# A change to a kernel

A Trainium2 kernel in raw Bass. Each change is traced through the code before it is run; then its result is given, and at the end why.

## The inputs

From the reference program:

~~~python
kernel_name = 'mk_xattn_ffn_d1_seqx_r8_f7d8eb'
~~~

The reference program's inputs, by name, type and shape:

~~~text
x: float32 [32, 56, 128]
ctx_1024: float32 [32, 1500, 128]
mask_BxSxS2_bf1: bool [32, 56, 1500]
L0_xattn_Wk: float32 [128, 128]
L0_xattn_bk: float32 [128]
L0_xattn_Wq: float32 [128, 128]
L0_xattn_bq: float32 [128]
L0_xattn_Wv: float32 [128, 128]
L0_xattn_bv: float32 [128]
L0_xattn_Wo: float32 [128, 128]
L0_xattn_bo: float32 [128]
L0_ffn_gate_w: float32 [128, 8]
L0_ffn_gate_b: float32 [8]
L0_ffn_w1: float32 [8, 128, 512]
L0_ffn_b1: float32 [8, 512]
L0_ffn_w2: float32 [8, 512, 128]
L0_ffn_b2: float32 [8, 128]
~~~

## The kernel

This version passes the check below. Parts that the changes do not touch are left out, as marked.

~~~python
from contextlib import ExitStack
import numpy as np
import concourse.bass as bass
from concourse import mybir
B, S, S2, D = 32, 56, 1500, 128
H, HD = 16, 8
E, FF, TOP_K = 8, 512, 2
CAP = int(1.25 * B * S / E)
SLOT_TILES, SLOT_TILE = 3, 96
SLOTS = SLOT_TILE * SLOT_TILES
PAD = 64
PAIRS = B // 2
GP = 2
GROUPS = PAIRS // GP
GT = GP * 2 * PAD
# ... lines 16 to 22 stand in the diff
REC = D + E + 2
RECS = 3
N_DST = TOP_K * PAIRS * 128
FAR = 8192.0
GONE = -1.0e30
CHUNKS = [(n, 4) for n in range(0, PAIRS, 4)]
KQ = 4
KCH = 25
N_KCH = S2 // KQ // KCH
# ... lines 32 to 38 stand in the diff
SCALE = float(1.0 / np.sqrt(np.float32(HD)))
# ... lines 40 to 46 stand in the diff
def post_order():
    uses = [("kept", 0), ("mean", 0)]
    for g in range(1, GROUPS + 3):
        for kind, t in (("mix", 2 * (g - 2) + 1), ("gate", g - 3), ("wo", g - 2), ("rank", g - 3), ("mix", 2 * (g - 1))):
            if 0 <= t < (PAIRS if kind == "mix" else GROUPS):
                uses.append((kind, t))
    return {use: i for i, use in enumerate(uses)}
RING, POST = act_order(), post_order()
def wait(eng, sem, value):
    if value <= 0:
        return
    eng.wait_ge(sem, value)
def hold(eng, passed):
    eng.sem_inc(passed, 1)
def build(nc, x, ctx_t, ctx, mask, wqk, wvo, consts_b, w1, b1, w2, b2, out):
    f32, bf16, i32, u8 = mybir.dt.float32, mybir.dt.bfloat16, mybir.dt.int32, mybir.dt.uint8
    ALU, ACT, X = mybir.AluOpType, mybir.ActivationFunctionType, mybir.AxisListType.X
    add, sub, mult = ALU.add, ALU.subtract, ALU.mult
    with ExitStack() as stack:
        def sb(name, shape, dt=f32):
            return stack.enter_context(nc.sbuf_tensor(name, shape, dt))
        def sem(name):
            return stack.enter_context(nc.semaphore(name))
        def dram(name, shape, dt=f32):
            return nc.dram_tensor(name, shape, dt, kind="Internal").ap()
        slots_d = dram("slots_d", (E * SLOTS, REC))
        choice_d = dram("choice_d", (N_DST, D))
        sums_d = dram("sums_d", (KQ * B, D))
        ident = sb("ident", [128, 128])
        warm = sb("warm", [128, 512], bf16)
        cb = sb("cb", [128, CB], bf16)
        ident_b, before, valid = cb[:, 0:128], cb[:, CB_BEFORE:CB_BEFORE + 128], cb[:, CB_VALID:CB_VALID + 128]
# ... lines 79 to 87 stand in the diff
        bo_s = wvo_s[:, WVO_BO:WVO]
        b1_s = sb("b1_s", [128, E, FC])
        b2_s = sb("b2_s", [128, E, D])
        xs = sb("xs", [128, PAIRS, D])
        x2 = sb("x2", [128, PAIRS, D])
        ctxT = sb("ctxT", [128, B, 2, PAD])
        m8 = sb("m8", [128, PAIRS, S], u8)
        mc = sb("mc", [128, PAIRS, S], bf16)
        some = sb("some", [128, PAIRS], bf16)
        bias = sb("bias", [128, PAIRS, PAD], bf16)
# ... lines 98 to 101 left out
        quarter = sb("quarter", [B, KQ, D])
        mean = sb("mean", [B, D])
        stat1, mv1 = sb("stat1", [128, GP, 6]), [sb(f"mv1_{i}", [128, GP, 2]) for i in range(2)]
        ve1, rs1, nb1 = (sb(n, [128, GP]) for n in ("ve1", "rs1", "nb1"))
# ... lines 106 to 113 stand in the diff
        probsT = [sb(f"probsT{p}", [128, HP, 128]) for p in range(GP)]
        rden = sb("rden", [128, GP, H])
        y = sb("y", [128, GP, D])
        yT = sb("yT", [128, GT])
# ... lines 118 to 120 left out
        xn2T = sb("xn2T", [128, GT])
# ... lines 122 to 127 left out
        earlier = sb("earlier", [128, E], bf16)
# ... lines 129 to 132 left out
        w1_s = sb("w1_s", [128, E, FF])
        w2_s = sb("w2_s", [128, E, FC, D])
# ... lines 135 to 141 left out
        zeros = sb("zeros", [128, E * SLOTS // 128, REC])
        chosen = sb("chosen", [128, TOP_K, PAIRS, D])
        score_p = stack.enter_context(nc.psum_tensor("score_p", [128, 2, 512], f32))
        bank = [score_p[:, i, :] for i in range(2)]
        bank += [stack.enter_context(nc.psum_tensor(f"bank{i}", [128, 512], f32)) for i in range(2, 8)]
        score_b, probT_b, ring_b, post_b = bank[0:2], bank[2:4], bank[4:6], bank[6:8]
        x_in = [sem(f"x_in{i}") for i in range(3)]
        ctx_in = [sem(f"ctx_in{i}") for i in range(3)]
        wqk_in, mask_in, wvo_in, wb_in, consts_in = (sem(n) for n in ("wqk_in", "mask_in", "wvo_in", "wb_in", "consts_in"))
        mean_done, meanT_ev, slow_dma, slow_step = (sem(n) for n in ("mean_done", "meanT_ev", "slow_dma", "slow_step"))
        slots_cleared, choices_cleared, zeros_done, empties_done = (
            sem(n) for n in ("slots_cleared", "choices_cleared", "zeros_done", "empties_done"))
        passed = {n: sem(f"passed_{n}") for n in ("dve", "pool", "act")}
        const_step, warm_done, one_done, bias_step, bias_done, bias_late, bias_gone, probs_clear, vals_clear = (
# ... lines 156 to 168 stand in the diff
        top_d, onehot_d, gap_d, ratio_d, weigh_step, weigh_d, taken_d, earlier_d, place, slot_d, token_d, lower_d = (
            sem(n) for n in ("top_d", "onehot_d", "gap_d", "ratio_d", "weigh_step", "weigh_d", "taken_d", "earlier_d", "place",
                             "slot_d", "token_d", "lower_d"))
        disp_out = [sem(f"disp_out{i}") for i in range(RECS)]
        w1_in, w2_in = sem("w1_in"), sem("w2_in")
        xg_in = [sem(f"xg_in{e}") for e in range(E)]
        xgT_d, xgT_ev, up_d, hid_a, hid_v = (sem(n) for n in ("xgT_d", "xgT_ev", "up_d", "hid_a", "hid_v"))
        down_d, b2w_d, upper_d, dst_d, ow_d = (sem(n) for n in ("down_d", "b2w_d", "upper_d", "dst_d", "ow_d"))
        comb_out = [sem(f"comb_out{i}") for i in range(2)]
        lower_in = sem("lower_in")
        upper_in = [sem(f"upper_in{c}") for c in range(len(CHUNKS))]
        lower_add, out_d, out_out = (sem(n) for n in ("lower_add", "out_d", "out_out"))
        block = stack.enter_context(nc.Block())
        slots_v = slots_d.rearrange("(e t p) r -> e p t r", t=SLOT_TILES, p=SLOT_TILE)
        choice_v = choice_d.rearrange("(k p n) d -> p k n d", k=TOP_K, p=128)
        w1v = w1.rearrange("e d f -> d e f")
        w2v = w2.rearrange("e (f p) d -> p e f d", p=128)
        def ring(kind, t):
            return ring_b[RING[kind, t] % 2]
        def filled(kind, t):
            return RING[kind, t] + 1
        def post(kind, t):
            return post_b[POST[kind, t] % 2]
        def posted(kind, t):
# ... lines 193 to 200 stand in the diff
            return bank[6 + e % 2][0:SLOT_TILE, D * t:D * (t + 1)]
        def load_upper(eng, c):
            n, size = CHUNKS[c]
            eng.dma_start(chosen[:, 1, n:n + size], choice_v[:, 1, n:n + size]).then_inc(upper_in[c], 16)
# ... lines 205 to 209 left out
        def _(sp):
            sp.dma_start(xs[:, 0:GP, :], x[:, 0:GP, :]).then_inc(x_in[0], 16)
            sp.dma_start(ctxT[:, 0:2 * GP], ctx_t[:, 0:2 * GP]).then_inc(ctx_in[0], 16)
            sp.dma_start(xs[:, GP:2 * GP, :], x[:, GP:2 * GP, :]).then_inc(x_in[1], 16)
# ... lines 214 to 230 stand in the diff
            for e in range(E):
                sp.dma_start(xg[:, e], slots_v[e]).then_inc(xg_in[e], 16)
            sp.wait_ge(comb_out[0], 16 * SLOT_TILES * 4)
            sp.wait_ge(comb_out[1], 16 * SLOT_TILES * 3)
            sp.dma_start(chosen[:, 0], choice_v[:, 0]).then_inc(lower_in, 16)
            sp.wait_ge(comb_out[1], 16 * SLOT_TILES * 4)
            for c in (0, 2):
                load_upper(sp, c)
            for c in (0, 2):
                store(sp, c)
            sp.wait_ge(out_out, 16 * len(CHUNKS))
            sp.wait_ge(slots_cleared, 16)
            sp.wait_ge(choices_cleared, 16 * TOP_K)
        @block.gpsimd
        def _(pool):
            gp = nc.gpsimd
# ... lines 247 to 285 left out
            def add_tokens(t):
                wait(pool, disp_out[t % RECS], 16 * TOP_K * GP * (t // RECS))
                gp.tensor_copy(rec[t % RECS][:, :, TOKEN], token[:, GP * t:GP * (t + 1)]).then_inc(token_d, 1)
            def power2(t):
                pool.wait_ge(ve2_d, t + 1)
                wait(pool, xn2_d, GP * t)
                gp.tensor_tensor(rs2[:], ve2[:], minus_half[:], ALU.pow).then_inc(rs2_d, 1)
# ... lines 293 to 311 left out
            def scatter(t):
                pool.wait_ge(xn2_d, GP * (t + 1))
                pool.wait_ge(lower_d, t + 1)
                pool.wait_ge(token_d, t + 1)
                pool.wait_ge(weigh_d, t + 1)
                pool.wait_ge(slot_d, t + 1)
                hold(pool, passed["pool"])
                if t == 0:
                    pool.wait_ge(slots_cleared, 16)
                for p in range(GP):
                    for k in range(TOP_K):
                        gp.indirect_dma_start(
                            out=slots_d, out_offset=bass.IndirectOffsetOnAxis(ap=slot_i[t % 2][:, k, p:p + 1], axis=0),
                            in_=rec[t % RECS][:, p, :], in_offset=None, bounds_check=E * SLOTS - 1,
                            oob_is_err=False).then_inc(disp_out[t % RECS], 16)
# ... lines 327 to 333 stand in the diff
            means()
            power1(2)
            gp.memset(zeros[:], 0.0).then_inc(zeros_done, 1)
            pool.wait_ge(zeros_done, 1)
            gp.memset(zeros[:, :, TOKEN], FAR).then_inc(empties_done, 1)
            pool.wait_ge(wvo_in, 16)
# ... lines 340 to 354 stand in the diff
                    for t in range(3 * g, min(3 * g + 3, GROUPS)):
                        add_bo(t)
            def send(e, i):
                if e == 0:
                    pool.wait_ge(choices_cleared, 16 * TOP_K)
# ... lines 360 to 370 left out
        def _(act):
            sc = nc.scalar
# ... lines 373 to 377 left out
            sc.activation(rows_kept[:], one_row[0:1, 0:1], ACT.Exp).then_inc(table_in, 1)
            def normalise(t):
                act.wait_ge(nb1_d, t + 1)
                if t:
                    act.wait_ge(ring_d, filled("norm", t - 1))
                for p in range(GP):
                    sc.activation(xn[:, p, :], xs[:, GP * t + p, :], ACT.Identity, bias=nb1[:, p:p + 1],
                                  scale=rs1[:, p:p + 1]).then_inc(xn_d, 1)
            def empty_queries(kind, t):
                act.wait_ge(ring_d, filled(kind, t))
                wait(act, score_d, GP * (t - 1))
# ... lines 389 to 403 stand in the diff
            def empty_norm(t):
                act.wait_ge(ring_d, filled("norm", t))
                if t:
                    act.wait_ge(ring_d, filled("qk" if t > 1 else "q", t - 1))
                sc.activation(xnT[:], ring("norm", t)[:, 0:GT], ACT.Copy).then_inc(ring_ev, 1)
            def empty_v(t):
                if t == 0:
                    act.wait_ge(vals_clear, 3)
                act.wait_ge(ring_d, filled("v", t))
                if t >= 2:
                    act.wait_ge(post_d, posted("mix", GP * (t - 1) - 1))
                for j in range(2):
                    half = slice(PAD * j, PAD * (j + 1))
                    last = sc.activation(vals[t % 2][half, :, :, (HD + 1) * j:(HD + 1) * j + HD],
# ... lines 418 to 420 left out
            def empty_y(t):
                act.wait_ge(ring_d, filled("y", t))
                if t:
                    act.wait_ge(post_d, posted("wo", t - 1))
                sc.activation(yT[:], ring("y", t)[:, 0:GT], ACT.Identity, bias=bv_s).then_inc(ring_ev, 1)
            def empty_moe(t):
                act.wait_ge(ring_d, filled("moe", t))
                if t:
                    act.wait_ge(post_d, posted("gate", t - 1))
                sc.activation(xn2T[:], ring("moe", t)[:, 0:GT], ACT.Copy).then_inc(ring_ev, 1)
            def exponential(n):
                if not 0 <= n < PAIRS:
                    return
                act.wait_ge(sub_d, n + 1)
                heads = probs[n % GP][:, :, 0:KEYS]
                sc.activation(heads, heads, ACT.Exp).then_inc(exp_d, 1)
            def evacuate(u):
                if not 0 <= u < UNITS:
                    return
                n, i = u // 2, u % 2
                act.wait_ge(probT_d, u + 1)
                if n >= 2:
                    act.wait_ge(post_d, posted("mix", n - 2))
                sc.activation(probsT[n % GP][:, 4 * i:4 * i + 4, :].rearrange("a h q -> a (h q)"), probT_b[i][:],
                              ACT.Copy).then_inc(probT_ev, 1)
            def ratios(t):
# ... lines 447 to 505 stand in the diff
                sc.activation(xgT[i][:], bank[4 + i][:, 0:SLOTS], ACT.Copy).then_inc(xgT_ev, 1)
                for f in (0, 2):
                    act.wait_ge(up_d, FC * e + f + 1)
                    sc.activation(hid[i][:, f, :], bank[f][:, 0:SLOTS], ACT.Relu, bias=b1_s[:, e, f:f + 1])\
# ... lines 510 to 518 left out
        def _(dve):
# ... lines 520 to 528 left out
            def statistics1(t):
                dve.wait_ge(tile_in(x_in, t), 16)
                hold(dve, passed["dve"])
                stats(GP * t, xs, stat1, mv1[t % 2], stat1_d, mv1_d, GP * t)
                wait(dve, rs1_d, t)
                ve.tensor_scalar(ve1[:], mv1[t % 2][:, :, 1], 1e-5, None, add).then_inc(ve1_d, 1)
            def shift1(t):
                dve.wait_ge(rs1_d, t + 1)
                wait(dve, xn_d, GP * t)
                ve.scalar_tensor_tensor(nb1[:], mv1[t % 2][:, :, 0], -1.0, rs1[:], mult, mult).then_inc(nb1_d, 1)
# ... lines 539 to 544 left out
            def softmax(n):
                if not 0 <= n < PAIRS:
                    return
                p = n % GP
                heads = score_p[:].rearrange("q i (h k) -> q (i h) k", k=PAD)[:, :, 0:KEYS]
                dve.wait_ge(score_d, n + 1)
                ve.reduce_max(row_max[:, p, :], heads, X).then_inc(max_d, 1)
                wait(dve, probT_d, 2 * n - 2)
                dve.wait_ge(max_d, n + 1)
                ve.tensor_tensor(probs[p][:, :, 0:KEYS], heads, row_max[:, p, :].unsqueeze(2).broadcast_to([128, H, KEYS]),
                                 sub).then_inc(sub_d, 1)
            def divide(n):
                t, p = n // GP, n % GP
                dve.wait_ge(post_d, posted("mix", n))
                heads = post("mix", n)[:, 0:HP * VW].rearrange("q (h d) -> q h d", d=HD + 1)
                ve.reciprocal(rden[:, p, :], heads[:, :, HD]).then_inc(rden_d, 1)
                dve.wait_ge(rden_d, n + 1)
                if t:
                    dve.wait_ge(ring_d, filled("y", t - 1))
                ve.tensor_tensor(y[:, p, :].rearrange("q (h d) -> q h d", d=HD), heads[:, :, 0:HD],
                                 rden[:, p, :].unsqueeze(2).broadcast_to([128, H, HD]), mult).then_inc(post_read, 1)
            def residual(t):
                dve.wait_ge(xbo_d, t + 1)
# ... lines 568 to 573 stand in the diff
                wait(dve, rs2_d, t)
                ve.tensor_scalar(ve2[:], mv2[t % 2][:, :, 1], 1e-5, None, add).then_inc(ve2_d, 1)
            def records(t):
                dve.wait_ge(rs2_d, t + 1)
                wait(dve, disp_out[t % RECS], 16 * TOP_K * GP * (t // RECS))
                hold(dve, passed["dve"])
                for p in range(GP):
                    ve.tensor_scalar(rec[t % RECS][:, p, 0:D], x2[:, GP * t + p, :], mv2[t % 2][:, p, 0:1], rs2[:, p:p + 1],
                                     sub, mult).then_inc(xn2_d, 1)
            def choose(t):
                gates = post("gate", t)
                dve.wait_ge(post_d, posted("gate", t))
# ... lines 586 to 590 left out
                for p in range(GP):
                    last = ve.max_index(top_i[:, p, :], top[:, p, :], gates[:, E * p:E * (p + 1)])
# ... lines 593 to 604 left out
            def slots(t):
# ... lines 606 to 615 left out
                if t >= 2:
                    dve.wait_ge(disp_out[(t - 2) % RECS], 16 * TOP_K * GP * ((t - 2) // RECS + 1))
                with nc.allow_low_precision(reason="slots are whole numbers, summed in float32"):
                    ve.reduce_sum(slot_i[t % 2][:], slot_k[:], X).then_inc(slot_d, 1)
            def mean_column(batches, last):
                dve.wait_ge(post_d, posted("mean", 0))
                n = batches.stop - batches.start
                step = ve.tensor_copy(ctxT[:, batches, :, S], post("mean", 0)[:, batches].unsqueeze(2).broadcast_to([128, n, 2]))
                step.then_inc(meanT_ev, 1)
                if last:
                    dve.wait_ge(meanT_ev, 2)
                    dve.sem_inc(post_read, 1)
# ... lines 628 to 634 stand in the diff
            for i in range(2):
                ve.memset(vals[i][0:PAD, :, :, HD], 1.0)
                last = ve.memset(vals[i][PAD:128, :, :, VW - 1], 1.0)
            last.then_inc(vals_clear, 1)
# ... lines 639 to 644 stand in the diff
            keep(slice(0, GP), 0)
# ... lines 646 to 654 stand in the diff
            ve.tensor_scalar(bias[:, GP:, S], some[:, GP:], GONE, None, mult).then_inc(bias_gone, 1)
            shift1(1)
            softmax(0)
            dve.wait_ge(post_d, posted("kept", 0))
            ve.reduce_sum(rows_kept[:], post("kept", 0)[0:1, 0:PAIRS], X).then_inc(post_read, 1)
            dve.wait_ge(post_read, posted("kept", 0))
            ve.tensor_scalar(all_gone[:], rows_kept[:], B * S - 0.5, None, ALU.is_lt).then_inc(flag_done, 1)
            statistics1(2)
            shift1(2)
            dve.wait_ge(ctx_in[0], 16)
            dve.wait_ge(ctx_in[1], 16)
            mean_column(slice(0, 4 * GP), False)
            statistics1(3)
            softmax(1)
            shift1(3)
# ... lines 670 to 694 stand in the diff
                    ve.tensor_scalar(hid[i][:, f, :], bank[f][:, 0:SLOTS], b1_s[:, e, f:f + 1], 0.0, add, ALU.max)\
                        .then_inc(hid_v, 1)
                dve.wait_ge(xg_in[e], 16)
                wait(dve, comb_out[i], 16 * SLOT_TILES * (e // 2))
                ve.tensor_scalar(upper[:], xg[:, e, :, LOWER], e - 0.5, float(PAIRS * 128), ALU.is_lt, mult)\
# ... lines 700 to 702 left out
                wait(dve, ow_d, SLOT_TILES * e)
# ... lines 704 to 724 left out
        def _(pe):
# ... lines 726 to 739 left out
            def norm(t):
# ... lines 741 to 748 left out
            def project(t):
                pe.wait_ge(ring_ev, filled("norm", t))
                to = take_ring("qk", t)
                project_queries(to)
                project_keys(to, t, GT).then_inc(ring_d, 1)
            def values(t):
                if t == 0:
                    pe.wait_ge(wvo_in, 16)
                pe.wait_ge(meanT_ev, 1 if t < 2 else 2)
                to = take_ring("v", t)
                for b in range(2 * GP):
                    last = mm(to[:, D * b:D * (b + 1)], ctxT[:, 2 * GP * t + b].rearrange("c j k -> c (j k)"),
                              wvo_s[:, 0:D], start=True, stop=True)
# ... lines 762 to 799 stand in the diff
                    return
                p, i = u // 2 % GP, u % 2
                if u == 0:
                    pe.wait_ge(probs_clear, GP)
                pe.wait_ge(exp_d, u // 2 + 1)
                wait(pe, probT_ev, u - 1)
                for h in range(4):
                    hp = 4 * i + h
                    last = tr(probT_b[i][:, 128 * h:128 * (h + 1)],
                              probs[p][:, 2 * hp:2 * hp + 2, :].rearrange("q h k -> q (h k)"), ident[:])
                last.then_inc(probT_d, 1)
            def mix(n):
# ... lines 812 to 817 left out
                for hp in range(HP):
                    for j in range(2):
                        last = mm(to[PAD * j:PAD * (j + 1), VW * hp:VW * (hp + 1)],
# ... lines 821 to 823 left out
            def turn_y(t):
                pe.wait_ge(post_read, posted("mix", GP * t + 1))
                transposes(take_ring("y", t), y).then_inc(ring_d, 1)
            def turn_moe(t):
                pe.wait_ge(xn2_d, GP * (t + 1))
                transposes(take_ring("moe", t), rec[t % RECS]).then_inc(ring_d, 1)
            def output(t):
                pe.wait_ge(ring_ev, filled("y", t))
                to = take_post("wo", t)
                for p in range(GP):
                    last = mm(to[:, 128 * p:128 * (p + 1)], yT[:, 128 * p:128 * (p + 1)], wvo_s[:, D:2 * D],
                              start=True, stop=True)
                last.then_inc(post_d, 1)
            def gate(t):
                pe.wait_ge(ring_ev, filled("moe", t))
                to = take_post("gate", t)
                mm(to[:, 0:GP * E], one_row[:], wvo_s[0:1, WVO_GB:WVO_GB + GP * E], start=True, stop=False,
                   skip_group_check=True)
                for p in range(GP):
                    last = mm(to[:, E * p:E * (p + 1)], xn2T[:, 128 * p:128 * (p + 1)],
                              wvo_s[:, WVO_GATE:WVO_GATE + E], start=False, stop=True, skip_group_check=True)
                last.then_inc(post_d, 1)
            def ranks(t):
# ... lines 847 to 852 left out
                mm(to, valid, earlier[:].unsqueeze(1).broadcast_to([128, GP, E]), start=False, stop=True,
                   skip_group_check=True).then_inc(post_d, 1)
            pe.wait_ge(warm_done, 1)
            keep_warm(WARM_START)
            pe.wait_ge(wqk_in, 16)
            project_keys(take_ring("k", 0), 0, 0).then_inc(ring_d, 1)
            pe.wait_ge(ident_done, 1)
# ... lines 860 to 906 stand in the diff
                for t in range(SLOT_TILES):
                    last = tr(bank[4 + i][:, SLOT_TILE * t:SLOT_TILE * (t + 1)], xg[:, e, t, 0:D],
                              ident[0:SLOT_TILE, 0:SLOT_TILE])
                last.then_inc(xgT_d, 1)
            def expert(e, i):
                if e == 0:
                    pe.wait_ge(w1_in, 16)
                pe.wait_ge(xgT_ev, e + 1)
                wait(pe, hid_a, 2 * e)
                wait(pe, hid_v, 2 * e)
# ... lines 917 to 924 left out
                if e < E - 1:
                    for f in range(FC):
                        pe.wait_ge(hid_v if f % 2 else hid_a, 2 * e + 1 + f // 2)
                        for t in range(SLOT_TILES):
                            last = mm(down(e, t), hid[i][:, f, SLOT_TILE * t:SLOT_TILE * (t + 1)], w2_s[:, e, f, :],
# ... lines 930 to 932 left out
                else:
                    for t in range(SLOT_TILES):
                        for f in range(FC):
                            if t == 0:
                                pe.wait_ge(hid_v if f % 2 else hid_a, 2 * e + 1 + f // 2)
                            last = mm(down(e, t), hid[i][:, f, SLOT_TILE * t:SLOT_TILE * (t + 1)], w2_s[:, e, f, :],
# ... lines 939 to 944 left out
def kernel(x, ctx_1024, mask_BxSxS2_bf1, L0_xattn_Wk, L0_xattn_bk, L0_xattn_Wq, L0_xattn_bq, L0_xattn_Wv,
# ... lines 946 to 949 left out
    def by_pair(a):
        a = np.asarray(a)
        padded = np.zeros((B, PAD, a.shape[2]), a.dtype)
        padded[:, 0:S] = a
        return padded.reshape(PAIRS, 2, PAD, a.shape[2]).transpose(1, 2, 0, 3).reshape(2 * PAD, PAIRS, a.shape[2])
    ctx_1024 = np.asarray(ctx_1024)
    ctx_t = np.zeros((D, B, 2, PAD), ctx_1024.dtype)
    ctx_t[:, :, :, 0:S] = ctx_1024[:, 0:S].transpose(2, 0, 1)[:, :, None]
    p, c = np.arange(128)[:, None], np.arange(128)[None, :]
    row_ok = p % PAD < S
# ... lines 960 to 966 stand in the diff
                          np.broadcast_to(np.tile(np.asarray(L0_ffn_gate_b), GP), (128, GP * E)),
                          np.broadcast_to(np.asarray(L0_xattn_bo), (128, D))], 1)
    consts_b = np.concatenate([p == c, (c > p) & row_ok, (c >= 0) & row_ok, np.arange(S)[None, :] <= p % PAD,
                               np.broadcast_to(np.tile(base, GP), (128, GP * E)), np.ones((128, 128))], 1)\
        .astype(mybir.dt.np(mybir.dt.bfloat16))
# ... lines 972 to 987 left out
    rows = run_bass_kernel_spmd(nc, [feed], core_ids=[0]).results[0]["out"]
    return np.ascontiguousarray(rows.reshape(2, PAD, PAIRS, D).transpose(2, 0, 1, 3).reshape(B, PAD, D)[:, 0:S])
~~~

## The check

Each version is built for the chip and then run in the instruction-level simulator with its race detector on. The run must end, and the outputs must be finite and agree with the reference within bounds. A version can fail by a data race, a semaphore race, a deadlock, NaN or inf, wrong values, a read of memory that it has not written, or a refusal by the build. The simulator fills memory that was never written with NaN and refuses most reads of bytes that still belong to an earlier tile. The race detector takes semaphore waits and drains, with what follows from them, as order. Queue order serves between TensorE's matmuls and transposes, except in the row-tile case below; on another engine it does not order a compute instruction's write after an earlier compute instruction's read, whatever the distance. It also counts as data races, when nothing orders them, two engines on one PSUM bank and 32-partition quadrant, reads included; two matmuls from different row tiles of one tiling mode into one bank and quadrant; and two Pool instructions in which different Q7 cores both read or both write the same 16 partitions, the cores being counted from each operand's start partition. A wait on an engine's compute instruction covers its earlier compute instructions. Most reads of SBUF or PSUM bytes last written under another tensor's name are refused, padding included.

## Change 1, to the kernel above

~~~diff
--- before.py
+++ after.py
@@ -16,7 +16,8 @@
 UNITS = 2 * PAIRS
 KEYS = S + 1
 HP = H // 2
-HALF = H // 2
+SLAB, SLABS = 32, 4
+SH = SLAB // HD
 VW = 2 * (HD + 1)
 FC = FF // 128
 WEIGHT, TOKEN, LOWER = D, D + E, D + E + 1
@@ -32,7 +33,7 @@
 WARM_START, WARM_SLOTS = 11, 20
 CB_BEFORE, CB_VALID, CB_CAUSAL, CB_BASE, CB_ONE = 128, 256, 384, 384 + S, 384 + S + GP * E
 CB = CB_ONE + 128
-WQK_LAST, WQK_HEAD, WQK_EXPERT, WQK_TOKEN = 2 * D + 3, 2 * D + 3 + E, 2 * D + 3 + E + HALF, 2 * D + 3 + 2 * E + HALF
+WQK_LAST, WQK_HEAD, WQK_EXPERT, WQK_TOKEN = 2 * D + 3, 2 * D + 3 + E, 2 * D + 3 + E + SH, 2 * D + 3 + 2 * E + SH
 WQK = WQK_TOKEN + PAIRS
 WVO_GATE, WVO_GB, WVO_BO = 2 * D, 2 * D + E, 2 * D + E + GP * E
 WVO = WVO_BO + D
@@ -40,7 +41,7 @@
 def act_order():
     uses = [("k", 0), ("norm", 0), ("q", 0), ("norm", 1), ("qk", 1), ("v", 0), ("norm", 2), ("qk", 2)]
     for g in range(1, GROUPS + 3):
-        for kind, t in (("moe", g - 3), ("norm", g + 2), ("y", g - 2), ("v", g), ("qk", g + 2)):
+        for kind, t in (("norm", g + 2), ("moe", g - 3), ("v", g), ("y", g - 2), ("qk", g + 2)):
             if 0 <= t < GROUPS:
                 uses.append((kind, t))
     return {use: i for i, use in enumerate(uses)}
@@ -79,9 +80,10 @@
         causal, base_row, one_row_b = cb[:, CB_CAUSAL:CB_CAUSAL + S], cb[0:1, CB_BASE:CB_BASE + GP * E], cb[0:1, CB_ONE:CB]
         wqk_s = sb("wqk_s", [128, WQK])
         bk_s, bv_s = wqk_s[:, 2 * D + 1:2 * D + 2], wqk_s[:, 2 * D + 2:2 * D + 3]
-        last_slot, head_of = wqk_s[:, WQK_LAST:WQK_LAST + E], wqk_s[:, WQK_HEAD:WQK_HEAD + HALF]
+        last_slot, head_of = wqk_s[:, WQK_LAST:WQK_LAST + E], wqk_s[:, WQK_HEAD:WQK_HEAD + SH]
         expert_no, token = wqk_s[:, WQK_EXPERT:WQK_EXPERT + E], wqk_s[:, WQK_TOKEN:WQK]
         bqs = sb("bqs", [128, 1])
+        bk_head = sb("bk_head", [128, SH])
         minus_half, minus_one = sb("minus_half", [128, GP]), sb("minus_one", [128, GP])
         one_row = sb("one_row", [1, 128])
         wvo_s = sb("wvo_s", [128, WVO])
@@ -106,8 +108,7 @@
         xn = sb("xn", [128, GP, D])
         xnT = sb("xnT", [128, GT])
         queries = [sb(f"queries{i}", [128, GT]) for i in range(2)]
-        keys = [sb(f"keys{i}", [128, GT]) for i in range(2)]
-        head_keys = [sb(f"head_keys{i}", [128, HALF, GT]) for i in range(2)]
+        head_keys = [sb(f"head_keys{i}", [128, SH, GT]) for i in range(2)]
         vals = [sb(f"vals{i}", [128, 2 * GP, HP, VW]) for i in range(2)]
         row_max = sb("row_max", [128, GP, H])
         probs = [sb(f"probs{p}", [128, H, PAD]) for p in range(GP)]
@@ -156,13 +157,11 @@
             sem(n) for n in ("const_step", "warm_done", "one_done", "bias_step", "bias_done", "bias_late", "bias_gone",
                              "probs_clear", "vals_clear"))
         table_in = sem("table_in")
-        ident_done, keys_clear, heads_clear = sem("ident_done"), sem("keys_clear"), sem("heads_clear")
+        ident_done, heads_clear, bk_head_done = sem("ident_done"), sem("heads_clear"), sem("bk_head_done")
         flag_step, flag_done, bqs_done = (sem(n) for n in ("flag_step", "flag_done", "bqs_done"))
         stat1_d, mv1_d, ve1_d, rs1_d, nb1_d, xn_d, xbo_d = (
             sem(n) for n in ("stat1_d", "mv1_d", "ve1_d", "rs1_d", "nb1_d", "xn_d", "xbo_d"))
         ring_d, ring_ev, post_d, post_read = (sem(n) for n in ("ring_d", "ring_ev", "post_d", "post_read"))
-        first_keys_d, second_keys_d = sem("first_keys_d"), sem("second_keys_d")
-        head_keys_in = [sem(f"head_keys_in{i}") for i in range(2)]
         score_d, max_d, sub_d, exp_d = (sem(n) for n in ("score_d", "max_d", "sub_d", "exp_d"))
         probT_d, probT_ev, rden_d, y_d = (sem(n) for n in ("probT_d", "probT_ev", "rden_d", "y_d"))
         stat2_d, mv2_d, ve2_d, rs2_d, xn2_d = (sem(n) for n in ("stat2_d", "mv2_d", "ve2_d", "rs2_d", "xn2_d"))
@@ -193,8 +192,6 @@
             return POST[kind, t] + 1
         def tile_in(sems, t):
             return sems[min(t, 2)]
-        def keys_copied(t):
-            return 16 * H * len(range(2 if t % 2 == 0 else 1, t + 1, 2))
         def down(e, t):
             if e == E - 1:
                 return bank[(4, 5, 7)[t]][0:SLOT_TILE, 0:D]
@@ -214,17 +211,15 @@
             sp.dma_start(ctxT[:, 2 * GP:4 * GP], ctx_t[:, 2 * GP:4 * GP]).then_inc(ctx_in[1], 16)
             sp.dma_start(xs[:, 2 * GP:, :], x[:, 2 * GP:, :]).then_inc(x_in[2], 16)
             sp.dma_start(ctxT[:, 4 * GP:], ctx_t[:, 4 * GP:]).then_inc(ctx_in[2], 16)
-            def spread_keys(t):
-                sp.wait_ge(ring_ev, filled("qk", t))
-                wait(sp, score_d, GP * (t - 1))
-                if t == 1:
-                    sp.wait_ge(heads_clear, 1)
-                for half in range(2):
-                    for h in range(HALF):
-                        rows = slice(PAD * half + HD * h, PAD * half + HD * (h + 1))
-                        sp.dma_start(head_keys[t % 2][rows, h, :], keys[t % 2][rows, :]).then_inc(head_keys_in[t % 2], 16)
-            for t in range(1, GROUPS):
-                spread_keys(t)
+            sp.wait_ge(empties_done, 2)
+            sp.wait_ge(wvo_in, 16)
+            sp.dma_start(slots_d.rearrange("(p a) r -> p a r", p=128), zeros[:]).then_inc(slots_cleared, 16)
+            for k in range(TOP_K):
+                sp.dma_start(choice_v[:, k], chosen[:, 0]).then_inc(choices_cleared, 16)
+            sp.dma_start(b1_s[:], b1).then_inc(wb_in, 16)
+            sp.dma_start(b2_s[:], b2.partition_broadcast(128).rearrange("p (e d) -> p e d", e=E)).then_inc(wb_in, 16)
+            sp.dma_start(w1_s[:], w1v).then_inc(w1_in, 16)
+            sp.dma_start(w2_s[:], w2v).then_inc(w2_in, 16)
             for i in range(RECS):
                 uses = len(range(i, GROUPS, RECS))
                 sp.wait_ge(disp_out[i], 16 * TOP_K * GP * uses)
@@ -327,7 +322,6 @@
             def add_bo(t):
                 gp.tensor_tensor(x2[:, GP * t:GP * (t + 1), :], xs[:, GP * t:GP * (t + 1), :],
                                  bo_s.unsqueeze(1).broadcast_to([128, GP, D]), add).then_inc(xbo_d, 1)
-            gp.memset(head_keys[1][:], 0.0).then_inc(heads_clear, 1)
             power1(0)
             power1(1)
             gp.memset(chosen[:, 0], 0.0).then_inc(empties_done, 1)
@@ -340,15 +334,15 @@
             for i in range(3):
                 pool.wait_ge(x_in[i], 16)
             for g in range(GROUPS + 4):
-                if 0 <= g - 3 < GROUPS:
-                    power2(g - 3)
-                    add_tokens(g - 3)
-                if 0 <= g - 4 < GROUPS:
-                    scatter(g - 4)
                 if 0 <= g + 3 < GROUPS:
                     power1(g + 3)
                 if 0 <= g - 3 < GROUPS:
                     weigh(g - 3)
+                if 0 <= g - 2 < GROUPS:
+                    power2(g - 2)
+                    add_tokens(g - 2)
+                if 0 <= g - 3 < GROUPS:
+                    scatter(g - 3)
                 if 0 <= g - 3 < GROUPS - 1:
                     count(g - 3)
                 if g < 3:
@@ -389,15 +383,12 @@
                 return sc.activation(queries[t % 2][:], ring(kind, t)[:, 0:GT], ACT.Identity, bias=bqs[:], scale=SCALE)
             def empty_keys(kind, t, first):
                 act.wait_ge(ring_d, filled(kind, t))
-                if t >= 3:
-                    act.wait_ge(head_keys_in[t % 2], keys_copied(t - 2))
-                if t == 2:
-                    act.wait_ge(first_keys_d, 1)
-                    act.wait_ge(second_keys_d, 1)
-                    hold(act, passed["act"])
-                return sc.activation(keys[t % 2][:].rearrange("p (b k) -> p b k", k=PAD)[:, :, 0:S],
-                                     ring(kind, t)[:, first:first + 2 * GP * S].rearrange("p (b k) -> p b k", k=S),
-                                     ACT.Identity, bias=bk_s)
+                wait(act, score_d, GP * (t - 1))
+                for h in range(SH):
+                    last = sc.activation(head_keys[t % 2][:, h, :].rearrange("p (b k) -> p b k", k=PAD)[:, :, 0:S],
+                                         ring(kind, t)[:, first:first + 2 * GP * S].rearrange("p (b k) -> p b k", k=S),
+                                         ACT.Identity, bias=bk_head[:, h:h + 1], scale=head_of[:, h:h + 1])
+                return last
             def empty_qk(t):
                 empty_queries("qk", t)
                 empty_keys("qk", t, GT).then_inc(ring_ev, 1)
@@ -447,59 +438,49 @@
                 act.wait_ge(gap_d, t + 1)
                 wait(act, weigh_d, t)
                 sc.activation(ratio[:], gap[:], ACT.Exp).then_inc(ratio_d, 1)
-            act.wait_ge(keys_clear, 2)
             act.wait_ge(wqk_in, 16)
             normalise(0)
+            act.wait_ge(bk_head_done, 1)
             empty_keys("k", 0, 0).then_inc(ring_ev, 1)
             empty_norm(0)
             act.wait_ge(bqs_done, 1)
             empty_queries("q", 0).then_inc(ring_ev, 1)
-            act.wait_ge(ring_ev, filled("k", 0))
-            for h in range(HALF):
-                last = sc.activation(head_keys[0][:, h, 128:GT], keys[0][:, 128:GT], ACT.Copy, scale=head_of[:, h:h + 1])
-            last.then_inc(second_keys_d, 1)
             normalise(1)
             empty_norm(1)
-            exponential(0)
             act.wait_ge(bias_step, 3)
             sc.activation(bias[:, GP:, 0:S], mc[:, GP:, :], ACT.Copy, bias=GONE, scale=-GONE).then_inc(bias_late, 1)
             empty_qk(1)
+            exponential(0)
             empty_v(0)
             normalise(2)
+            evacuate(0)
+            evacuate(1)
             empty_norm(2)
+            exponential(1)
             normalise(3)
-            for g in range(GROUPS + 2):
-                if 1 <= g < GROUPS:
+            empty_qk(2)
+            empty_norm(3)
+            for g in range(1, GROUPS + 3):
+                if 0 <= g - 3 < GROUPS:
+                    empty_moe(g - 3)
+                if 0 <= g < GROUPS:
                     empty_v(g)
+                if 0 <= g - 2 < GROUPS:
+                    empty_y(g - 2)
+                evacuate(4 * (g - 1) + 2)
+                exponential(GP * g)
+                if 0 <= g - 3 < GROUPS:
+                    ratios(g - 3)
                 evacuate(4 * (g - 1) + 3)
+                if 0 <= g + 3 < GROUPS:
+                    normalise(g + 3)
                 if 0 <= g + 2 < GROUPS:
                     empty_qk(g + 2)
-                if 0 <= g - 2 < GROUPS:
-                    empty_moe(g - 2)
+                evacuate(4 * g)
+                evacuate(4 * g + 1)
+                exponential(GP * g + 1)
                 if 0 <= g + 3 < GROUPS:
                     empty_norm(g + 3)
-                exponential(GP * g + 1)
-                evacuate(4 * g)
-                if 0 <= g - 1 < GROUPS:
-                    empty_y(g - 1)
-                if 0 <= g - 2 < GROUPS:
-                    ratios(g - 2)
-                evacuate(4 * g + 1)
-                evacuate(4 * g + 2)
-                exponential(GP * g + 2)
-                if 0 <= g + 4 < GROUPS:
-                    normalise(g + 4)
-                if g == 0:
-                    act.wait_ge(empties_done, 2)
-                    act.dma_start(slots_d.rearrange("(p a) r -> p a r", p=128), zeros[:]).then_inc(slots_cleared, 16)
-                    for k in range(TOP_K):
-                        act.dma_start(choice_v[:, k], chosen[:, 0]).then_inc(choices_cleared, 16)
-                    act.dma_start(b1_s[:], b1).then_inc(wb_in, 16)
-                if g == 1:
-                    act.dma_start(b2_s[:], b2.partition_broadcast(128).rearrange("p (e d) -> p e d", e=E)).then_inc(wb_in, 16)
-                    act.dma_start(w1_s[:], w1v).then_inc(w1_in, 16)
-                if g == 3:
-                    act.dma_start(w2_s[:], w2v).then_inc(w2_in, 16)
             act.wait_ge(wb_in, 32)
             def expert(e, i):
                 act.wait_ge(xgT_d, e + 1)
@@ -568,6 +549,7 @@
                 dve.wait_ge(post_d, posted("wo", t))
                 tiles = x2[:, GP * t:GP * (t + 1), :].rearrange("q p d -> q (p d)")
                 ve.tensor_tensor(tiles, tiles, post("wo", t)[:, 0:GT], add).then_inc(post_read, 1)
+            def statistics2(t):
                 dve.wait_ge(post_read, posted("wo", t))
                 hold(dve, passed["dve"])
                 stats(GP * t, x2, stat2, mv2[t % 2], stat2_d, mv2_d, GP * t)
@@ -628,7 +610,7 @@
             ve.memset(warm[:], 1.0).then_inc(warm_done, 1)
             ve.memset(one_row[:], 1.0).then_inc(one_done, 1)
             for i in range(2):
-                ve.memset(keys[i][:], 0.0).then_inc(keys_clear, 1)
+                ve.memset(head_keys[i][:].rearrange("p h (b k) -> p h b k", k=PAD)[:, :, :, S], 0.0).then_inc(heads_clear, 1)
             for p in range(GP):
                 ve.memset(probs[p][:, :, KEYS:PAD], 0.0).then_inc(probs_clear, 1)
             dve.wait_ge(vals_clear, 2)
@@ -639,6 +621,7 @@
             statistics1(0)
             dve.wait_ge(wqk_in, 16)
             ve.tensor_scalar(bqs[:], wqk_s[:, 2 * D:2 * D + 1], SCALE, None, mult).then_inc(bqs_done, 1)
+            ve.tensor_scalar(bk_head[:], head_of, bk_s, None, mult).then_inc(bk_head_done, 1)
             shift1(0)
             dve.wait_ge(mask_in, 16)
             dve.wait_ge(consts_in, 16)
@@ -646,9 +629,6 @@
             ve.tensor_scalar(bias[:, 0:GP, 0:S], mc[:, 0:GP, :], -1.0, -GONE, add, mult).then_inc(bias_done, 1)
             dve.wait_ge(bias_step, 2)
             ve.tensor_scalar(bias[:, 0:GP, S], some[:, 0:GP], GONE, None, mult).then_inc(bias_done, 1)
-            dve.wait_ge(ring_ev, filled("k", 0))
-            ve.tensor_tensor(head_keys[0][:, :, 0:128], keys[0][:, 0:128].unsqueeze(1).broadcast_to([128, HALF, 128]),
-                             head_of.unsqueeze(2).broadcast_to([128, HALF, 128]), mult).then_inc(first_keys_d, 1)
             statistics1(1)
             keep(slice(GP, PAIRS), 2)
             dve.wait_ge(bias_step, 4)
@@ -670,25 +650,27 @@
             dve.wait_ge(ctx_in[2], 16)
             mean_column(slice(4 * GP, B), True)
             statistics1(4)
-            for g in range(2, GROUPS + 4):
-                softmax(GP * (g - 1))
-                if 0 <= g - 3 < GROUPS:
-                    residual(g - 3)
-                if 0 <= g + 2 < GROUPS:
-                    shift1(g + 2)
-                if 0 <= g - 4 < GROUPS:
-                    slots(g - 4)
-                softmax(GP * (g - 1) + 1)
-                if 0 <= g - 3 < GROUPS:
-                    records(g - 3)
-                if 0 <= g - 2 < GROUPS:
-                    divide(GP * (g - 2))
-                if 0 <= g + 3 < GROUPS:
-                    statistics1(g + 3)
+            for g in range(1, GROUPS + 3):
                 if 0 <= g - 2 < GROUPS:
                     divide(GP * (g - 2) + 1)
+                softmax(GP * g)
                 if 0 <= g - 3 < GROUPS:
                     choose(g - 3)
+                if 0 <= g - 2 < GROUPS:
+                    residual(g - 2)
+                if 0 <= g + 3 < GROUPS:
+                    shift1(g + 3)
+                if 0 <= g - 2 < GROUPS:
+                    statistics2(g - 2)
+                if 0 <= g - 3 < GROUPS:
+                    slots(g - 3)
+                softmax(GP * g + 1)
+                if 0 <= g - 2 < GROUPS:
+                    records(g - 2)
+                if 0 <= g + 4 < GROUPS:
+                    statistics1(g + 4)
+                if 0 <= g - 1 < GROUPS:
+                    divide(GP * (g - 1))
             def expert(e, i):
                 for f in (1, 3):
                     dve.wait_ge(up_d, FC * e + f + 1)
@@ -762,38 +744,37 @@
                 last.then_inc(ring_d, 1)
             def score_heads(i):
                 return score_b[i].rearrange("q (h k) -> q h k", k=PAD)[:, :, 0:KEYS]
-            def lay_bias(n, i):
-                wait(pe, sub_d, n)
-                mm(score_heads(i), ident_b, bias[:, n, 0:KEYS].unsqueeze(1).broadcast_to([128, HALF, KEYS]),
+            def lay_bias(n, i, heads):
+                mm(score_heads(i)[:, heads, :], ident_b,
+                   bias[:, n, 0:KEYS].unsqueeze(1).broadcast_to([128, heads.stop - heads.start, KEYS]),
                    start=True, stop=False, skip_group_check=True)
-            def scores_begin(n):
-                if not 0 <= n < PAIRS:
-                    return
-                if n == 0:
-                    pe.wait_ge(consts_in, 16)
-                    pe.wait_ge(bias_done, 2)
-                if n == GP:
-                    pe.wait_ge(bias_late, 1)
-                    pe.wait_ge(bias_gone, 1)
-                lay_bias(n, 0)
             def scores(n):
                 if not 0 <= n < PAIRS:
                     return
                 t = n // GP
-                if t == 0:
-                    pe.wait_ge(ring_ev, filled("q", 0))
-                    pe.wait_ge(second_keys_d if n else first_keys_d, 1)
-                elif n % GP == 0:
-                    pe.wait_ge(ring_ev, filled("qk", t))
-                    pe.wait_ge(head_keys_in[t % 2], keys_copied(t))
-                lay_bias(n, 1)
-                for j in range(2):
-                    first = 128 * (n % GP) + PAD * j
-                    for i in range(2):
-                        lanes = slice(HALF * HD * i, HALF * HD * (i + 1))
-                        last = mm(score_heads(i)[PAD * j:PAD * (j + 1)], queries[t % 2][lanes, first:first + PAD],
-                                  head_keys[t % 2][lanes, :, first:first + KEYS], start=False, stop=True,
-                                  skip_group_check=True)
+                if n == 0:
+                    pe.wait_ge(consts_in, 16)
+                    pe.wait_ge(bias_done, 2)
+                    pe.wait_ge(heads_clear, 2)
+                if n == GP:
+                    pe.wait_ge(bias_late, 1)
+                    pe.wait_ge(bias_gone, 1)
+                wait(pe, sub_d, n)
+                lay_bias(n, 0, slice(0, 2 * SH))
+                lay_bias(n, 1, slice(0, SH))
+                if n % GP == 0:
+                    pe.wait_ge(ring_ev, filled("qk" if t else "q", t))
+                for half in range(2):
+                    if half:
+                        lay_bias(n, 1, slice(SH, 2 * SH))
+                    heads = slice(SH * half, SH * (half + 1))
+                    for j in range(2):
+                        first = 128 * (n % GP) + PAD * j
+                        for i in range(2):
+                            lanes = slice(SLAB * (2 * i + half), SLAB * (2 * i + half + 1))
+                            last = mm(score_heads(i)[PAD * j:PAD * (j + 1), heads, :], queries[t % 2][lanes, first:first + PAD],
+                                      head_keys[t % 2][lanes, :, first:first + KEYS], start=False, stop=True,
+                                      skip_group_check=True)
                 last.then_inc(score_d, 1)
             def transpose_probs(u):
                 if not 0 <= u < UNITS:
@@ -860,47 +841,44 @@
             norm(0)
             pe.wait_ge(ring_ev, filled("norm", 0))
             project_queries(take_ring("q", 0)).then_inc(ring_d, 1)
-            scores_begin(0)
             scores(0)
             pe.wait_ge(bias_step, 4)
             mm(post("kept", 0)[0:1, 0:PAIRS], valid[:, 0:1], some[:], start=True, stop=True).then_inc(post_d, 1)
             norm(1)
             project(1)
-            scores_begin(1)
-            scores(1)
             pe.wait_ge(mean_done, 1)
             tr(post("mean", 0)[:, 0:B], mean[:], ident[0:B, 0:B]).then_inc(post_d, 1)
+            scores(1)
+            values(0)
             transpose_probs(0)
-            values(0)
+            transpose_probs(1)
             norm(2)
             project(2)
             for g in range(1, GROUPS + 3):
-                if 0 <= g - 3 < GROUPS:
-                    turn_moe(g - 3)
-                scores_begin(GP * g)
                 if 0 <= g + 2 < GROUPS:
                     norm(g + 2)
                 mix(GP * (g - 2) + 1)
-                transpose_probs(4 * (g - 1) + 1)
+                scores(GP * g)
                 if 0 <= g - 3 < GROUPS:
-                    gate(g - 3)
-                scores(GP * g)
-                if 0 <= g - 2 < GROUPS:
-                    turn_y(g - 2)
+                    turn_moe(g - 3)
                 if 0 <= g < GROUPS:
                     values(g)
                 transpose_probs(4 * (g - 1) + 2)
+                if 0 <= g - 3 < GROUPS:
+                    gate(g - 3)
+                if 0 <= g - 2 < GROUPS:
+                    turn_y(g - 2)
+                transpose_probs(4 * (g - 1) + 3)
+                if 0 <= g + 2 < GROUPS:
+                    project(g + 2)
                 if 0 <= g - 2 < GROUPS:
                     output(g - 2)
-                scores_begin(GP * g + 1)
-                if 0 <= g + 2 < GROUPS:
-                    project(g + 2)
+                scores(GP * g + 1)
                 if 0 <= g - 3 < GROUPS:
                     ranks(g - 3)
-                transpose_probs(4 * (g - 1) + 3)
-                scores(GP * g + 1)
                 mix(GP * (g - 1))
                 transpose_probs(4 * g)
+                transpose_probs(4 * g + 1)
             def transpose_slots(e, i):
                 pe.wait_ge(xg_in[e], 16)
                 wait(pe, xgT_ev, e - 1)
@@ -960,7 +938,7 @@
     base = SLOTS * np.arange(E)[None, :]
     wqk = np.concatenate([np.asarray(L0_xattn_Wq), np.asarray(L0_xattn_Wk), np.asarray(L0_xattn_bq)[:, None],
                           np.asarray(L0_xattn_bk)[:, None], np.asarray(L0_xattn_bv)[:, None],
-                          np.where(row_ok, base + CAP - 0.5, -FAR), p % PAD // HD == np.arange(HALF)[None, :],
+                          np.where(row_ok, base + CAP - 0.5, -FAR), p % SLAB // HD == np.arange(SH)[None, :],
                           np.broadcast_to(np.arange(E)[None, :], (128, E)),
                           p * PAIRS + np.arange(PAIRS)[None, :]], 1).astype(np.float32)
     wvo = np.concatenate([np.asarray(L0_xattn_Wv), np.asarray(L0_xattn_Wo), np.asarray(L0_ffn_gate_w),
~~~

### Trace

1. Hunks in order.
- Constants: SLAB=32, SLABS=4, SH=4 replace HALF=8; the WQK offsets shrink.
- `act_order`: the loop becomes norm, moe, v, y, qk.
- Buffers: `bk_head` [128,4] is new, `head_keys` becomes [128,4,256], and `keys` goes.
- Semaphores: `bk_head_done` is new; `keys_clear`, `first_keys_d`, `second_keys_d` and `head_keys_in` go.
- SP: `spread_keys` goes; the clears and the b1, b2, w1, w2 loads arrive.
- Pool: the `head_keys` memset goes and the loop is reordered.
- ACT: `empty_keys` writes `head_keys` directly; the sequence is reordered.
- DVE: `statistics2` is split off, there is a column-S memset, `bk_head`, and a new loop.
- PE: `lay_bias` takes heads, `scores` uses 32-lane slabs, and there is a new loop.
- Host: `head_of` is `p % 32 // 8`.

2. Head mapping. Lanes are `SLAB*(2*i+half)`, and slot h of a slab is global head 4(2i+half)+h = 8i+4half+h. The output is `score_heads(i)[..., SH*half+h]`, the same head. The output shape is [64,4,57] and the moving operand is [32,4,57]. `head_of[p,h]` is 1 exactly for the head's eight lanes. The layout agrees.

3. Value of `head_keys`. ACTIVATE gives scale*in+bias = head_of*in + head_of*bk, equal to the old masked keys. `bk_head` is written by DVE after `wqk_in`, and ACT waits `bk_head_done`, 1. Both [128,1] operands are legal.

4. Are all read columns written? Reads are first..first+56 in each 64-column block. ACT writes 0:56. Column 56 comes from the DVE memset `[:, :, :, S]`, and `scores(0)` waits `heads_clear`, 2. Columns 57-63 are unread. ACT no longer waits for the memset, but the bytes are disjoint and PE waits for both writers. Column S stays zero because no later write touches it.

5. Accumulation bits. `lay_bias(n,0,0:8)` opens bank 0 with start=True. Bank 1 opens with heads 0:4 only. After half 0, `lay_bias(n,1,4:8)` clears bank 1's bits again while heads 0:4 are complete. The Trainium skill's PSUM page says that a first_mm matmul clears bits, not data, so those sums survive. Half 1 adds only to heads 4:8, whose bits were just set. Bank 0 gets no second start and its eight heads keep their bits. Values hold.

6. Do row tiles collide? Bank 0 gets row tile 0 in half 0 and row tile 32 in half 1; bank 1 gets 64, then 96. Different row tiles of one mode into one bank and quadrant would count as a race. Between the halves stands `lay_bias(n,1,slice(SH,2*SH))`, with `ident_b` stationary over all 128 rows. It is in another tiling mode and occupies every row group, so the tiles of the two halves cannot run beside each other. Within a half, i=0 and i=1 use different banks, and j changes only the column tile. The next pair opens with full-array biases again. How the detector treats this separator is not printed; by the stated rule ("one tiling mode") and the physical overlap of sub-arrays, it orders them.

7. WAR on `head_keys` and `queries`. Group t reuses buffer t%2, and both empties wait `score_d` 2(t-1). At t=2 that is 2, pairs 0 and 1 done; at t=3 it is 4. The removed copy semaphores are not needed.

8. Ring order. PE: k0, norm0, q0, norm1, qk1, v0, norm2, qk2, then norm(g+2), moe(g-3), v(g), y(g-2), qk(g+2). ACT: k0, norm0, q0, norm1, qk1, v0, norm2, qk2, norm3, then moe, v, y, qk(g+2), norm(g+3). The shifted norm is the next trip's first entry. Both equal `act_order`, up to moe7 at g=10.

9. Post order. PE at g: mix 2g-3, gate g-3, wo g-2, rank g-3, mix 2g-2. DVE reads divide(2g-3), choose, residual, slots, divide(2g-2). Both match `post_order`; g=9 gives mix15, gate6, wo7, rank6.

10. Deadlock at the start? `scores(0)` needs q0, `bias_done` and `heads_clear`, all early. ACT's `exponential(0)` follows qk1, which needs `project(1)`, then norm1, then nb1_d 2. `shift1(1)` precedes `softmax(0)`. `scores(1)` needs sub_d 1, and `values(0)` needs meanT_ev 1, which DVE gives before `softmax(1)`. `transpose_probs(0)` and `(1)` need exp_d 1, and ACT evacuates both before `empty_norm(2)`. `normalise(3)` needs `shift1(3)` and Pool's `power1(3)` at g=0. No cycle.

11. Trip g=1. PE runs norm3, scores(2), v1, transposes 2 and 3, qk3, scores(3), mix(0), transposes 4 and 5. ACT's `empty_qk(3)` needs score_d 4. `scores(3)` needs sub_d 3 from `softmax(2)` and nothing later from ACT. `evacuate(4)` needs mix 0, which precedes transpose 4. This trip closes.

12. Trip g=5. ACT's `normalise(8)` is absent. PE: `output(3)` needs y3 emptied, which ACT does before `evacuate(18)`. DVE's `softmax(11)` follows `slots(2)`, which needs `ranks(2)`; PE issues that after `scores(11)`, needing only sub_d 11 from `softmax(10)`. Pool: `weigh(2)` needs choose(2) and its ratio, `power2(3)` needs `statistics2(3)`, which DVE runs before `slots(2)`, and `scatter(2)` needs slots(2). `records(3)` needs rs2_d 4, already issued before that scatter. No cycle. `turn_moe(2)` needs records(2), done in trip 4.

13. `count(t)` now follows `scatter(t)`. `ranks(t+1)` is one trip later, so it waits without a cycle. The waits inside `count`, `weigh` and `ranks` are left out.

14. Tail. g=8: divide(13), divide(14). g=9: divide(15), choose(6), residual(7), slots(6), records(7). g=10: turn_moe(7), gate(7), choose(7), slots(7). Pool scatters group 7 at g=10. Choose and slots alternate as before.

15. Same-engine WAR on DVE. `statistics1(g+4)` writes mv1 read by `shift1(g+2)`; softmax waits on `max_d` stand between, covering it. For g=1, shift1(3) is followed by `meanT_ev` 2 and softmax(2). `mv2[t%2]` has self waits between records(t-2) and statistics2(t). `rden` and `row_max` are covered by the intervening `rden_d` and `max_d` waits.

16. `records(g-2)` relative to scatter. For t=3 it waits disp_out[0] ≥ 64, the whole of scatter(0), issued at Pool g=3; DVE is at g=5. `slots(t)` waits on scatter(t-2), issued in the trip before. Each threshold has one group of increments possible.

17. SP clears. Both memsets are covered by `empties_done`, 2. Scatter 0 waits `slots_cleared`, and `send` waits `choices_cleared`. `wb_in` still totals 32. `wvo_in` is loaded in unprinted lines; none of SP's printed loads is that load, so SP does not appear to wait on itself.

18. Space falls: `keys` goes and `head_keys` halves. No old name (`keys`, HALF, `first_keys_d`) is left in the printed users.

19. Weighing. No fault was found. The riskiest access is row tile 32 into bank 0 after row tile 0; `lay_bias(n, 1, slice(SH, 2 * SH))` closes it. The remaining doubt lies in hidden waits around the new Pool and DVE orders. The forecast is that it passes.

Verdict before the run: it passes the check (chance of passing: 80 in 100).

### Result

The version failed with a data race.

~~~text
PsumBankConflict: PSUM bank conflict (core 0): PE WRITE(score_p) and the earlier PE WRITE(score_p) both use PSUM bank 0, partitions 0-31, and nothing orders them: the earlier instruction is PE instruction #18 and engine PE is only synchronized with PE instructions through #15. PSUM collision: two Tensor Engine matmuls from different row tiles (stationary operands at SBUF partitions 0 and 32, tiling mode 32x64) write the same PSUM bank quadrant (partitions 0-63 and 0-63) without ordering. The PE array runs different row tiles of one tiling mode concurrently; on trn2 this is NRT error 1004 (PSUM_COLLISION) at 4 or more fp32 columns per matmul and silently wrong sums at 1-2 columns.
Prior Instruction I-1920 :  PE Matmult wait:S[ring_ev]>=3 out=[dt.float32@score_p_set:[[1024, 64], [64, 4], [1, 57]]] in=[dt.float32@head_keys0_set:[[1024, 32], [256, 4], [1, 57]], dt.float32@queries0_set:[[256, 32], [1, 64]]] start_tensor_calc=False stop_tensor_calc=True tile_size=(32, 64) tile_position=(0, 0) 
Current Instruction I-1925 :  PE Matmult out=[dt.float32@score_p_set+256:[[1024, 64], [64, 4], [1, 57]]] in=[dt.float32@head_keys0_set+32768:[[1024, 32], [256, 4], [1, 57]], dt.float32@queries0_set+8192:[[256, 32], [1, 64]]] start_tensor_calc=False stop_tensor_calc=True tile_size=(32, 64) tile_position=(32, 0) 
~~~

## Trying a fix

The message names two PE matmuls of `scores(0)` into bank 0: half 0 from row tile 0 (earlier, PE #18, I-1920) and half 1 from row tile 32 (current, I-1925), both with tiling mode 32x64 on partitions 0-63. PE is synchronized only through #15. The change split each bank's 64 lanes into two 32-lane slabs, `lanes = slice(SLAB * (2 * i + half), ...)`, so bank 0 takes tiles 0 and 32 and bank 1 takes 64 and 96. Step 6 took the full-array `lay_bias(n, 1, slice(SH, 2 * SH))` between the halves for order; in the check it supplies none. The repair needs a completion wait on half 0, or an explicit drain, before half 1. Placed after that bias, it covers both banks and both `j`. Between pairs `wait(pe, sub_d, n)` already orders the tiles, so only this place needs mending.

~~~diff
--- before.py
+++ after.py
@@ -164,4 +164,5 @@
         ring_d, ring_ev, post_d, post_read = (sem(n) for n in ("ring_d", "ring_ev", "post_d", "post_read"))
         score_d, max_d, sub_d, exp_d = (sem(n) for n in ("score_d", "max_d", "sub_d", "exp_d"))
+        half_d = sem("half_d")
         probT_d, probT_ev, rden_d, y_d = (sem(n) for n in ("probT_d", "probT_ev", "rden_d", "y_d"))
         stat2_d, mv2_d, ve2_d, rs2_d, xn2_d = (sem(n) for n in ("stat2_d", "mv2_d", "ve2_d", "rs2_d", "xn2_d"))
@@ -768,4 +769,5 @@
                     if half:
                         lay_bias(n, 1, slice(SH, 2 * SH))
+                        pe.wait_ge(half_d, n + 1)
                     heads = slice(SH * half, SH * (half + 1))
                     for j in range(2):
@@ -776,5 +778,5 @@
                                       head_keys[t % 2][lanes, :, first:first + KEYS], start=False, stop=True,
                                       skip_group_check=True)
-                last.then_inc(score_d, 1)
+                    last.then_inc((half_d, score_d)[half], 1)
             def transpose_probs(u):
                 if not 0 <= u < UNITS:
~~~

The last matmul of half 0 raises `half_d` once per pair, and PE waits for `n + 1` before half 1, so all four earlier row-tile matmuls are complete. `score_d` still rises once per pair, after half 1. Each later `half_d` increment follows the wait, so the count cannot race, and PE waits only on work already issued. The change dropped more semaphores than the one added. The remaining risk is a second fault in the reordered loops that the early stop hid. Chance of passing: 76 in 100.

The patched version passed the check.

The pass confirms that a completion wait between the halves orders the row tiles of both banks; the patched version was not run on a chip. It cures the fault. Half 1's score matmuls cannot overlap half 0's; the bias matmul between the halves stands before the wait and is not held by it. The slabs and the new loop orders stay, and the printed code shows no other place to mend.

## Why change 1 failed

The deciding rule is in the stated check: queue order serves between TensorE's matmuls and transposes, except between two matmuls from different row tiles of one tiling mode into one bank and quadrant. In the kernel before the change the lanes began at `HALF * HD * i` and were 64 wide, so each score bank had one row tile and needed no wait inside a pair.

The Trainium skill's PSUM page gives error 1004 as measured for two row tiles of one tiling mode in one bank and quadrant at four or more fp32 columns. Here each matmul writes 4 × 57 = 228. Whether the full-row bias matmul between them would keep them apart on a chip was not run, so harm there is unclear.

The trace in hindsight. Step 6 went wrong. It found the exact pair ("Bank 0 gets row tile 0 in half 0 and row tile 32 in half 1") and then closed it with "so the tiles of the two halves cannot run beside each other". It assumed that a full-row matmul in another tiling mode orders the tiles on either side of it.

The stated check does not grant that. It accepts waits and drains as order, and excludes two matmuls from different row tiles of one tiling mode into one bank and quadrant from PE queue order. "One tiling mode" describes the two colliding matmuls, not what lies between them. The changed `scores` has no wait between the halves, which was enough to see the race. The patched version keeps that bias matmul, adds the wait and passes.

Step 19 repeated the error by naming that bias matmul as the closing line. Step 16 has a slip that does not bear on the result: `slots(t)` runs on DVE at g=t+3 and Pool issues `scatter(t-2)` at g=t+1, so the scatter is issued two trips before, not in the trip before.

To carry over. When a matmul group is re-split so that one PSUM bank and quadrant receives several row tiles of one tiling mode, look for a semaphore wait on completion, or a drain, between them. A full-array matmul issued in between is not accepted as order.
